# A change to a kernel

A Trainium2 kernel in raw Bass. Each change is traced through the code before it is run; then its result is given, and at the end why.

## The inputs

From the reference program:

~~~python
kernel_name = 'mk_recurrent_d1_jaxref_r8_1e2448'
~~~

The reference program's inputs, by name, type and shape:

~~~text
L0_attn_hidden_states: float32 [2, 512, 512]
L0_attn_in_proj_w: float32 [18560, 512]
L0_attn_conv_w: float32 [10240, 1, 4]
L0_attn_conv_b: float32 [10240]
L0_attn_dt_bias: float32 [128]
L0_attn_D: float32 [128]
L0_attn_norm_w: float32 [8192]
L0_attn_out_proj_w: float32 [512, 8192]
L0_ffn_w1: int32 [5504, 64]
L0_ffn_s1: float32 [11008]
L0_ffn_w2: int32 [5504, 64]
L0_ffn_s2: float32 [11008]
L0_ffn_w3: int32 [5504, 64]
L0_ffn_s3: float32 [11008]
~~~

## The kernel

This version passes the check below. Parts that the changes do not touch are left out, as marked.

~~~python
from contextlib import ExitStack
import concourse.bass as bass
from concourse import mybir
ALU = mybir.AluOpType
ACT = mybir.ActivationFunctionType
F32 = mybir.dt.float32
R32 = mybir.dt.float32r
I32 = mybir.dt.int32
P = 128
SEQS, SEQ, DIM = 2, 512, 512
KT = DIM // P
HEADS, HD = 128, 64
GROUPS, CHUNK = 8, 128
INTER = HEADS * HD
GCH = INTER // GROUPS
HALF = GCH // 2
GH = HEADS // GROUPS
NC = SEQ // CHUNK
TT = SEQS * SEQ // P
CONVS = GCH // P + 2
TILES = GCH // P
BODIES = SEQS * GROUPS
NQ = 4
Q_DT, Q_DEC, Q_CS, Q_CD = range(NQ)
EPS = 1e-5
DT_MIN, DT_MAX = 0.001, 100.0
HIDDEN = 1376
MT = HIDDEN // P
MREST = HIDDEN - MT * P
LM_BUFS = 4
SH = 4
Q_BUFS = (2, 1, 1)
LN_TILES = [(0, 2), (2, 4), (4, 8)]
X_POS = [0, 2, 4, 5, 6, 7, 8, 9]
BC_POS = [1, 3]
class Body:
    def __init__(self, n, seq, group):
        self.n, self.seq, self.group = n, seq, group
    def plus(self, d):
        m = self.seq + d
        if m == self.seq:
            return self
        return Body(self.n + d, m % SEQS, self.group + m // SEQS if m // SEQS else self.group)
    def exists(self):
        return not isinstance(self.n, int) or 0 <= self.n < BODIES
    def is_number(self, n):
        return isinstance(self.n, int) and self.n == n
def at(body, k, d):
    k += d
    return body.plus(k // TILES), k % TILES
def wait(eng, sem, count):
    if isinstance(count, int) and count <= 0:
        return
    eng.wait_ge(sem, count)
FILL, DRAIN = Body(-1, 1, -1), Body(BODIES, 0, GROUPS)
# ... lines 56 to 65 left out
def paired(n):
    return TILES // 2 <= n < TILES * (BODIES - 1) + TILES // 2
def group_exists(group):
    return not isinstance(group, int) or 0 <= group < GROUPS
def gate_piece(body, k):
    if body.seq == 1 and k >= 2:
        group, pos = body.group + 1, k - 2
    elif body.seq == 0 and k < 2:
        group, pos = body.group, k + 6
    else:
        return []
    return [(group, pos)] if group_exists(group) else []
def out_piece(body, k):
    return [(body.group, k)] if body.seq == 0 and body.exists() else []
def bc_piece(body, k):
    nx = body.plus(1)
    first = 3 if nx.seq else 2
    return [(nx, 1 if k == 4 else 0)] if k in (first, 4) and nx.exists() else []
def split_mm(pe, dst, terms):
    for i, (a_hi, a_lo, b_hi, b_lo) in enumerate(terms):
        pe.matmul(dst, a_hi, b_hi, start=(i == 0), stop=False)
        pe.matmul(dst, a_hi, b_lo, start=False, stop=False)
        mm = pe.matmul(dst, a_lo, b_hi, start=False, stop=(i == len(terms) - 1))
    return mm
def by_head(ap):
    return ap.rearrange("p (c j d) -> p c j d", j=2, d=HD)
def per_token(hp, q, k, chunks):
    return (hp[:, q, k, :].rearrange("p (j c) -> p c j", j=2)[:, 0:chunks, :].unsqueeze(3)
            .broadcast_to((P, chunks, 2, HD)))
def build(nc, x, w_conv, w_gate, w_out, w_dt, conv_p, norm_p, head_p, consts, w1q, w1s, w3q, w3s,
# ... lines 96 to 98 left out
    cs_d = nc.dram_tensor("cs_d", (SEQS, HEADS, SEQ), F32).ap()
    e_d = nc.dram_tensor("e_d", (SEQS, HEADS, SEQ), F32).ap()
    hp_d = nc.dram_tensor("hp_d", (SEQS, P, NQ, GROUPS, TILES, 2 * NC), F32).ap()
    mamba_d = nc.dram_tensor("mamba_d", (TT, P, DIM), F32).ap()
    with ExitStack() as ctx:
        def sem(name):
            return ctx.enter_context(nc.semaphore(name))
        def alloc(stack, name, shape, dt=F32):
            return stack.enter_context(nc.sbuf_tensor(name, [P] + shape, dt))
# ... lines 108 to 181 left out
        bank = [ctx.enter_context(nc.psum_tensor(f"bank{i}", [P, 512], F32)) for i in range(8)]
# ... lines 183 to 201 left out
        pa = sem("pa")
        pd = sem("pd")
        dt_done, wg_done = sem("dt_done"), sem("wg_done")
        qt_tr = sem("qt_tr")
# ... lines 206 to 235 left out
        min_done, exp_done, sc_done = sem("min_done"), sem("exp_done"), sem("sc_done")
# ... lines 237 to 261 left out
        def sums(body):
            return ps_x if body.is_number(BODIES - 1) else ps_g
        half = [slice(NC * b, NC * (b + 1)) for b in range(SEQS)]
        def token_steps(eng, b):
            eng.wait_ge(pa, (N_SOFT + N_EXPS) * b + N_SOFT)
            eng.wait_ge(pd, N_PD * b + 1)
            eng.tensor_tensor(qt[Q_DT][:, half[b], :], qt[Q_DT][:, half[b], :], ecs[:, half[b], :],
                              ALU.add).then_inc(dt_done, 1)
            eng.wait_ge(dt_done, 3 * b + 1)
            eng.tensor_scalar(qt[Q_DT][:, half[b], :], qt[Q_DT][:, half[b], :], DT_MIN, DT_MAX, ALU.max,
                              ALU.min).then_inc(dt_done, 1)
            eng.wait_ge(dt_done, 3 * b + 2)
            eng.tensor_scalar(qt[Q_CD][:, half[b], :], qt[Q_DT][:, half[b], :], heads[:, 2:3], None,
                              ALU.mult).then_inc(dt_done, 1)
        block = ctx.enter_context(nc.Block())
        N_SOFT = 3
        N_EXPS = NC + 1
        N_PD = 1 + NC
        def gate_raw_tile(group, pos):
            return [raw_g[:, :], raw_o[:, :], gate[:, 2, :], gate[:, 3, :]][pos] if group == 0 and pos < 4 else raw_g[:, :]
        def wait_gate_piece(eng, group, pos):
            if group == 0 and pos < 4:
                eng.wait_ge(gate0_in[pos], 16)
            else:
                eng.wait_ge(rawg_in, 16 * (8 * group + pos - 3))
        def bc_tile(body, i):
            return b_t[:, :] if i == 0 else c_t[:, body.seq, :]
        def bc_raw(body):
            if body.n == 0:
                return lm[3][:, 0:NC, :].rearrange("p c l -> p (c l)")
            return raw_g[:, :] if body.seq else raw_o[:, :]
        def sq_tile(kp):
            return sq_sum[:, :] if kp == 0 else gate[:, kp % 4, :]
        def gate_bank(body, k):
            return ps_g if body.exists() else (ps_y if k == 6 else ps_x)
        def wait_hp(eng, body):
            if body.n == 0:
                eng.wait_ge(hp0_ev, NQ)
            else:
                eng.wait_ge(hp_in[body.seq], 16 * (body.group + body.seq))
        def store_out(sp, t):
            sp.wait_ge(r2_done, t + 1)
            h = col_parts(t)[0]
            sp.dma_start(out_t[t][:, h], fh[:, t % 2, h]).then_inc(o_out[t % 2], 16)
# ... lines 306 to 309 left out
            def load_hp(body):
                wait(sp, st_done, TILES * (body.n - 1))
                sp.dma_start(hp[body.seq][:, :, :, :], hp_d[body.seq, :, :, body.group]).then_inc(hp_in[body.seq], 16)
# ... lines 313 to 369 left out
            def load_x(kx):
                wait(sp, wlo_x, kx - 1)
                sp.dma_start(raw_x[:, kx % 2, :], w_conv[0, X_POS[kx]]).then_inc(rawx_in[kx % 2], 16)
            def load_gate(pos):
                if pos < 4:
                    sp.dma_start(gate_raw_tile(0, pos), w_gate[0, pos]).then_inc(gate0_in[pos], 16)
                else:
                    sp.wait_ge(wlo_g, 1 if pos == 4 else pos)
                    sp.dma_start(raw_g[:, :], w_gate[0, pos]).then_inc(rawg_in, 16)
# ... lines 379 to 397 left out
            def load_up(m, k, m_rows, parts=(0, 1)):
                for i in parts:
                    wq, ws = ((w1q, w1s), (w3q, w3s))[i]
                    kb = k % Q_BUFS[i]
                    wait(sp, flo_done[i], m + 1 - Q_BUFS[i])
                    v = [up_cols(t, m_rows) for t in (q_raw[i][kb], q_s[i][kb])]
                    sp.dma_start(v[0], wq[:, :, bass.ds(m * P, m_rows)]).then_inc(q_in[i][kb], 16)
                    sp.dma_start(v[1], ws[:, :, bass.ds(m * P, m_rows)]).then_inc(q_in[i][kb], 16)
            def load_down(m, m_rows):
                wait(sp, flo_done[2], m)
                sp.dma_start(q_raw[2][0][0:m_rows, :], w2q[bass.ds(m * P, m_rows), :]).then_inc(q_in[2][0], 16)
                sp.dma_start(q_s[2][0][0:m_rows, :], w2s[bass.ds(m * P, m_rows), :]).then_inc(q_in[2][0], 16)
            def ahead(s):
                if s == 4:
                    sp.wait_ge(xp_done, TILES * BODIES)
                    load_up(0, 0, P)
                if s == 5:
                    load_up(1, 1, P, (0,))
                    load_down(0, P)
                if s == 7:
                    load_up(1, 1, P, (1,))
# ... lines 419 to 422 left out
            def load_q(m, k, rows):
                load_up(m, k, rows)
                load_down(m - 1, P)
# ... lines 426 to 441 left out
        def _(pe):
            def fp32_chunks(dst, lhs, rhs, chunks):
                for c in chunks:
                    mm = pe.matmul(dst[:, c * P:(c + 1) * P], lhs(c), rhs(c), start=True, stop=True)
                return mm
            def project_bc(bd, i):
                pe.wait_ge(wlo_b, 2 * bd.n + i + 1)
                t = slice(bd.seq * SEQ, (bd.seq + 1) * SEQ)
                split_mm(pe, ps_g[:, :], [
                    (conv_hi[2][:, q, :], conv_lo[2][:, q, :], xn_hi[:, q, t], xn_lo[:, q, t])
                    for q in range(KT)]).then_inc(bp_done, 1)
            def y_off(body, k):
                n = TILES * body.n + k
                pv, kp = at(body, k, -1)
                if pv.exists():
                    pe.wait_ge(st_done, n)
                    pe.wait_ge(y1_done, n - 1 if paired(n) and k % 2 else n)
                    fp32_chunks(ps_y, lambda c: state[:, c - 1, :], lambda c: c_t[:, pv.seq, c * P:(c + 1) * P],
                                range(1, NC)).then_inc(yo_done, 1)
# ... lines 461 to 470 left out
            def diag(n, dst):
                pe.wait_ge(xdt_done, n + 1)
                pe.wait_ge(sc_done, n + 1)
                for c in range(NC):
                    for j in range(2):
                        mm = pe.matmul(dst[HD * j:HD * j + HD, c * P:(c + 1) * P],
                                       xdt[n % 2][:, c * P + HD * j:c * P + HD * j + HD],
                                       lm[n % LM_BUFS][:, NC * j + c, :], start=True, stop=True)
                mm.then_inc(yd_done, 1)
            def two_diags(body, k):
                n = TILES * body.n + k
                pe.wait_ge(t0_done, n)
                diag(n - 1, ps_y)
                pe.wait_ge(xw_done, n + 1)
                diag(n, ps_x)
            def y_diag(body, k):
                n = TILES * body.n + k
                if body.exists():
                    if n == 0:
                        pe.wait_ge(pa, N_SOFT + N_EXPS + 1)
                        pe.wait_ge(pd, N_PD + 1)
                    wait(pe, t0_done, n)
                    diag(n, ps_y)
                    state_mm(body, k)
# ... lines 495 to 586 left out
            def turn_x(body, k):
                n = TILES * body.n + k
                bd, k1 = at(body, k, 1)
                if bd.exists():
                    pe.wait_ge(xs_done, TILES * bd.n + k1 + 1)
                    wait(pe, st_done, n + 1)
                    for c in range(NC):
                        mm = pe.transpose(ps_x[:, c * P:(c + 1) * P], xt[:, k1 % 4, c * P:(c + 1) * P], ident[:, :])
                    mm.then_inc(tx_done, 1)
            def step(body, k):
                y_off(body, k)
                conv(body, k)
                if paired(TILES * body.n + k) and k % 2 == 0:
                    state_mm(body, k)
                    gate_mm(body, k)
                    out_mm(body, k)
                elif paired(TILES * body.n + k):
                    two_diags(body, k)
                    gate_mm(body, k)
                    state_mm(body, k)
                    out_mm(body, k)
                elif body.is_number(BODIES - 1) and k == 5:
                    gate_mm(body, k)
                    y_diag(body, k)
                    out_mm(body, k)
                elif body.is_number(BODIES - 1) and k in (6, 7):
                    out_mm(body, k)
                    y_diag(body, k)
# ... lines 615 to 618 left out
                    up(0, 0, P, 0, k - 6)
                elif body.is_number(0) and k == 2:
                    y_diag(body, k)
                    gate_mm(body, k)
                elif body.is_number(0) and k == 3:
                    second_values()
                    y_diag(body, k)
# ... lines 626 to 635 left out
            def turn(t):
                pe.wait_ge(xn_done, t + 1)
                wait(pe, xnlo_done, t - 3)
                for k in range(KT):
                    mm = pe.transpose(bank[4 + t % 4][:, k * P:(k + 1) * P], x_in[:, t, k * P:(k + 1) * P], ident[:, :])
                mm.then_inc(xnt_done, 1)
# ... lines 642 to 651 left out
            def turn_q(b):
                for q in range(NQ):
                    for c in range(NC):
                        mm = pe.transpose(qt_bank[q][:, c * P:(c + 1) * P], qt[q][:, NC * b + c, :], ident[:, :])
                    mm.then_inc(qt_tr, 1)
            def second_values():
                pe.wait_ge(wg_done, 4)
                pe.wait_ge(qt_ev, NQ)
                turn_q(1)
# ... lines 661 to 668 left out
            pe.wait_ge(pa, 1)
            pe.wait_ge(pd, 1)
            conv(FILL, 5)
            for t in range(NC, TT):
# ... lines 673 to 709 left out
            def tile(m, k, rows):
                for b in range(SEQS):
                    for i in range(2):
                        up(m, k, rows, b, i)
# ... lines 714 to 732 left out
        def _(act):
            def round_x(body, k):
                bd, kx = at(body, k, 4)
                if bd.exists():
                    m = TILES * bd.n + kx
                    act.wait_ge(rawx_in[kx % 2], 16 * (TILES // 2 * bd.n + kx // 2 + 1))
                    wait(act, xp_done, m - 1)
                    act.activation(conv_hi[kx % 2][:, :, :], raw_x[:, kx % 2, :].rearrange("p (k j) -> p k j", k=KT),
                                   ACT.Copy).then_inc(whi_x, 1)
# ... lines 742 to 753 left out
            def round_bc(body, k):
                for bd, i in bc_piece(body, k):
                    act.wait_ge(rawb_in, 16 * (2 * bd.n + i + 1))
                    wait(act, bp_done, 2 * bd.n + i)
                    act.activation(conv_hi[2][:, :, :], bc_raw(bd).rearrange("p (k j) -> p k j", k=KT),
                                   ACT.Copy).then_inc(whi_b, 1)
            def round_gate(body, k):
                for group, pos in gate_piece(body, k):
                    wait_gate_piece(act, group, pos)
                    wait(act, gate_done, 2 * TILES * (group - 1) + TILES + (4 if pos < 4 else 8))
                    act.activation(gate_hi[pos // 4][:, pos % 4, :], raw_g[:, :], ACT.Copy).then_inc(whi_g, 1)
# ... lines 765 to 781 left out
            def weights(body, k):
                round_x(body, k)
                raw_bc(body, k)
                round_bc(body, k)
                round_gate(body, k)
                round_out(body, k)
# ... lines 788 to 798 left out
            def silu_gate(bd, kg):
                m = TILES * bd.n + kg
                act.wait_ge(gev_done, m + 1)
                act.activation(gate[:, kg % 4, :], gate[:, kg % 4, :], ACT.Silu).then_inc(gs_done, 1)
            def silu_x(bd, kx):
                m = TILES * bd.n + kx
                act.wait_ge(taps_x, 3 * m + 3)
                wait(act, y1_done, m - 3)
                act.activation(xt[:, kx % 4, :], z[:, kx % 2, :], ACT.Silu).then_inc(xs_done, 1)
# ... lines 808 to 816 left out
            def silu_bc(nx, i):
                act.wait_ge(taps_b, 3 * (2 * nx.n + i) + 3)
                act.activation(bc_tile(nx, i), bc_tile(nx, i), ACT.Silu).then_inc(bs_done, 1)
# ... lines 820 to 839 left out
            def late_silu(body, k):
                bd, kx = at(body, k, 3)
                if bd.exists():
                    silu_x(bd, kx)
            def work_b(body, k):
                raw_x_conv(body, k)
                rest(body, k)
# ... lines 847 to 868 left out
            def step(body, k):
                work_a(body, k)
                weights(body, k)
                work_b(body, k)
            def round_xn(b):
                for t in range(NC * b, NC * b + NC):
                    act.wait_ge(xnt_done, t + 1)
                    act.activation(xn_hi[:, :, t * P:(t + 1) * P],
                                   bank[4 + t % 4][:, :].rearrange("p (k j) -> p k j", k=KT), ACT.Copy
                                   ).then_inc(xnhi_done, 1)
            def softplus(b, src):
                soft_exp(b, src)
                soft_ln(b)
# ... lines 882 to 890 left out
            def soft_ln(b):
                act.wait_ge(pa, (N_SOFT + N_EXPS) * b + 2)
                act.activation(ecs[:, half[b], :], soft[:, half[b], :], ACT.Ln, bias=1.0).then_inc(pa, 1)
            def send_sums(b):
                act.wait_ge(pd, N_PD * (b + 1))
                act.dma_start(cs_d[b].rearrange("h (c l) -> h c l", c=NC), qt[Q_CS][:, half[b], :]).then_inc(cs_out[b], 16)
            def decays(b):
                act.activation(ecs[:, half[b], :], qt[Q_CS][:, half[b], :], ACT.Exp).then_inc(pa, 1)
                for c in range(NC * b, NC * b + NC):
                    act.activation(qt[Q_DEC][:, c, :], qt[Q_CS][:, c, :], ACT.Exp, bias=qt[Q_CS][:, c, CHUNK - 1:CHUNK],
                                   scale=-1.0).then_inc(pa, 1)
                act.wait_ge(pa, (N_SOFT + N_EXPS) * b + N_SOFT + 1)
                act.dma_start(e_d[b].rearrange("h (c l) -> h c l", c=NC), ecs[:, half[b], :]).then_inc(e_out[b], 16)
            def stage_hp(b):
                if b:
                    act.wait_ge(hp_out, 16 * b)
                for q in (Q_CS, Q_CD):
                    act.wait_ge(qt_tr, NQ * b + q + 1)
                    act.activation(stage[:, q, :, :, :].rearrange("p g k (j c) -> p c (g k) j", c=NC),
                                   qt_bank[q][:, :].rearrange("p (c u j) -> p c u j", c=NC, j=2),
                                   ACT.Copy, scale=-1.0 if q == Q_CS else 1.0).then_inc(qt_ev, 1)
            def first_hp():
                for q in range(NQ):
                    act.wait_ge(qt_tr, q + 1)
                    act.activation(hp[0][:, q, :, :].rearrange("p k (j c) -> p c k j", c=NC),
                                   qt_bank[q][:, :].rearrange("p (c g k j) -> p g c k j", c=NC, g=GROUPS, j=2)[:, 0],
                                   ACT.Copy, scale=-1.0 if q == Q_CS else 1.0).then_inc(hp0_ev, 1)
            act.dma_start(ident[:, :], consts[0]).then_inc(ident_in, 16)
            act.wait_ge(x_in_s[NC - 1], 16)
            act.dma_start(heads[:, :], head_p).then_inc(small_in, 16)
            act.dma_start(cw_all[:, :, :, :], conv_p).then_inc(small_in, 16)
            act.dma_start(mask[:, :], consts[1]).then_inc(small_in, 16)
            act.dma_start(nw_all[:, :, :], norm_p).then_inc(small_in, 16)
            act.wait_ge(wdt_in, 16)
            act.activation(wdt_hi[:, :, :], wdt_raw[:, :, :], ACT.Copy).then_inc(wdt_s, 1)
            round_xn(0)
            round_bc(FILL, 2)
            round_x(FILL, 4)
            round_x(FILL, 5)
            softplus(0, ps_a)
            raw_bc(FILL, 4)
            round_bc(FILL, 4)
            raw_x_conv(FILL, 5)
            round_x(FILL, 6)
            send_sums(0)
            round_xn(1)
            decays(0)
            act.wait_ge(dmm_done, 1)
            for j in range(2):
                o = slice(HD * j, HD * j + HD)
                act.activation(dc_all[o, :, :], ps_x[o, o].rearrange("p (g k) -> p g k", g=GROUPS), ACT.Copy
                               ).then_inc(dc_done, 1)
            raw_bc(FILL, 5)
            silu_bc(Body(0, 0, 0), 0)
            raw_x_conv(FILL, 6)
            first_hp()
            silu_bc(Body(0, 0, 0), 1)
            silu_x(Body(0, 0, 0), 0)
            silu_x(Body(0, 0, 0), 1)
            gate_raw(FILL, 6)
            round_x(FILL, 7)
            work_a(FILL, 7)
            raw_x_conv(FILL, 7)
            gate_raw(FILL, 7)
            stage_hp(0)
            soft_exp(1, ps_y)
            def send_hp(k):
                for b in range(SEQS):
                    if k == 2 * b + 1:
                        act.wait_ge(qt_ev, NQ * (b + 1))
                        act.dma_start(hp_d[b], stage[:, :, :, :, :]).then_inc(hp_out, 16)
            def first_steps(body, k):
                if k in (1, 2):
                    raw_x_conv(body, k)
                    round_x(body, k)
                if k == 2:
                    send_sums(1)
                    decays(1)
                if k == 3:
                    stage_hp(1)
                else:
                    work_a(body, k)
                if k in (0, 3):
                    raw_x_conv(body, k)
                    round_x(body, k)
                if k == 0:
                    soft_ln(1)
                if k == 3:
                    work_a(body, k)
                round_bc(body, k)
                round_gate(body, k)
                round_out(body, k)
                rest(body, k)
                send_hp(k)
            def step(body, k):
                if body.n == 0 and k < 4:
                    first_steps(body, k)
                else:
                    work_a(body, k)
                    weights(body, k)
                    work_b(body, k)
            def unpack(m, k, h, rows, parts):
                for i in parts:
                    act.wait_ge(val_done[i], m + 1)
                    if i < 2:
                        wait(act, up_done, 2 * m - 2)
                        act.activation(up_hi[i][k][:, :, 0:rows],
                                       up_cols(q_s[i][k % Q_BUFS[i]], rows),
                                       ACT.Copy).then_inc(fhi_done[i], 1)
                    else:
                        act.activation(w2_hi[0:rows, m, :], q_s[i][0][0:rows, :], ACT.Copy).then_inc(fhi_done[i], 1)
            def ahead(s):
                if s == 5:
                    act.wait_ge(bs_done, 2 * BODIES)
                    act.wait_ge(wlo_g, 8 * GROUPS)
                    act.wait_ge(wlo_o, TILES * GROUPS)
                if s in (5, 6):
                    unpack(0, 0, 0, P, UP[s - 5:s - 4])
            def drain(k):
                if k == 1:
                    unpack(1, 1, 0, P, UP)
            over_bodies(act, step, ahead, drain=drain)
            act.wait_ge(acc_done, NC * BODIES)
            unpack(0, 0, 0, P, DOWN)
            def silus_up(m, k, rows):
                for b in range(SEQS):
                    act.wait_ge(up_done, 2 * m + b + 1)
                    wait(act, fm_done, 2 * m + b - 1)
                    act.activation(fa[0:rows, b, :], bank[4 * k + 2 * b][0:rows, :], ACT.Silu).then_inc(fs_done, 1)
            def hidden(m, k, rows):
                for b in range(SEQS):
                    act.wait_ge(fm_done, 2 * m + b + 1)
                    act.activation(h_hi[0:rows, m, b * SEQ:(b + 1) * SEQ], fh[0:rows, b, :],
                                   ACT.Copy).then_inc(hhi_done, 1)
            staggered(act, unpack, hidden, silus_up)
            for t in range(TT):
                for i, h in enumerate(col_parts(t)):
                    act.wait_ge(dn_done, t + i + 1)
                    if t == 0:
                        act.wait_ge(hlo_done, 2 * (MT + 1))
                    wait(act, o_out[t % 2], 16 * (t // 2))
                    src = bank[4 + t % 4] if i == 0 else bank[0]
                    act.activation(fh[:, t % 2, h], src[:, h], ACT.Silu).then_inc(g_done, 1)
            act.wait_ge(r2_done, TT + 1)
            act.dma_start(out_t[TT - 1][:, DIM // 2:DIM], fh[:, (TT - 1) % 2, DIM // 2:DIM]).then_inc(o_out[(TT - 1) % 2], 16)
        @block.vector
        def _(dve):
            def taps(bd, pos, dst, src, ready, done, i):
                dve.wait_ge(ready, i + 1)
                for d in range(1, 4):
                    if d > 1:
                        dve.wait_ge(done, 3 * i + d - 1)
                    dve.scalar_tensor_tensor(dst[:, d:SEQ], src[:, 0:SEQ - d], cw_all[:, bd.group, pos, 3 - d:4 - d],
                                             dst[:, d:SEQ], ALU.mult, ALU.add).then_inc(done, 1)
            def mask_gm(body, k):
                n = TILES * body.n + k
                nx = body.plus(1)
                if k == 7 and nx.exists():
                    dve.wait_ge(gm_mm, nx.n + 1)
                    wait(dve, sc_done, n + 1)
                    dve.tensor_tensor(gm[:, :, :], ps_g[:, :].rearrange("p (c l) -> p c l", c=NC),
                                      mask[:, :].unsqueeze(1).broadcast_to((P, NC, CHUNK)), ALU.mult
                                      ).then_inc(gm_done, 1)
            def smallest(body, k):
                bd, kr = at(body, k, 2)
                if bd.exists():
                    m = TILES * bd.n + kr
                    if kr == 0:
                        wait_hp(dve, bd)
                    dve.wait_ge(row_in[m % LM_BUFS], 16 * (m // LM_BUFS + 1))
                    dve.scalar_tensor_tensor(lm[m % LM_BUFS][:, :, :],
                                             hp[bd.seq][:, Q_CS, kr, :].unsqueeze(2).broadcast_to((P, 2 * NC, CHUNK)),
                                             -1.0, lm[m % LM_BUFS][:, :, :], ALU.mult, ALU.min).then_inc(min_done, 1)
            def scores(body, k):
                bd, k1 = at(body, k, 1)
                if bd.exists():
                    m = TILES * bd.n + k1
                    dve.wait_ge(exp_done, m + 1)
                    if k1 == 0:
                        dve.wait_ge(gm_done, bd.n + 1)
                    lm_c = lm[m % LM_BUFS][:, :, :].rearrange("p (j c) l -> p j (c l)", j=2)
                    dve.scalar_tensor_tensor(lm_c, lm_c, 1.0, gm[:, :, :].rearrange("p c l -> p (c l)").unsqueeze(1)
                                             .broadcast_to((P, 2, SEQ)), ALU.mult, ALU.mult).then_inc(sc_done, 1)
            def step(body, k):
                n = TILES * body.n + k
                nx = body.plus(1)
                pv, kp = at(body, k, -1)
                before = body.plus(-1)
                if k == 1 and before.exists():
                    dve.wait_ge(ss_mm, before.n + 1)
                    wait(dve, rv_done, before.n)
                    if body.exists():
                        dve.tensor_reduce(tok_sum[:, :], sums(before)[:, :].rearrange("p (c j) -> p c j", c=NC),
                                          mybir.AxisListType.X, ALU.add).then_inc(red_done, 1)
                        dve.wait_ge(red_done, before.n + 1)
                    dve.tensor_scalar(rstd_sum[:, :], tok_sum[:, :] if body.exists() else sums(before)[:, 0:NC], EPS,
                                      None, ALU.add).then_inc(rs_done, 1)
                if body.exists():
                    dve.wait_ge(tx_done, n + 1)
                    if k == 0:
                        wait_hp(dve, body)
                    wait(dve, yd_done, n - 1)
                    dve.tensor_tensor(by_head(xdt[n % 2][:, :]), by_head(ps_x[:, :]),
                                      per_token(hp[body.seq], Q_DT, k, NC), ALU.mult).then_inc(xdt_done, 1)
                    wait(dve, st_mm, n)
                    dve.tensor_tensor(by_head(xw[:, :]), by_head(ps_x[:, 0:(NC - 1) * P]),
                                      per_token(hp[body.seq], Q_DEC, k, NC - 1), ALU.mult).then_inc(xw_done, 1)
                if pv.exists():
                    dve.wait_ge(yo_done, n)
                    dve.wait_ge(ec_in[kp % 2], 32 * (TILES // 2 * pv.n + kp // 2 + 1))
                    dve.tensor_tensor(ec[kp % 2][:, :], ps_y[:, P:NC * P], ec[kp % 2][:, :], ALU.mult
                                      ).then_inc(t0_done, 1)
                if k == 0 and body.exists():
                    dve.wait_ge(bt_mm, body.n + 1)
                    wait(dve, st_mm, n)
                    dve.tensor_copy(b_tok[:, :, :], ps_g[:, :].rearrange("p (c n) -> p c n", c=NC)
                                    ).then_inc(bt_done, 1)
                mask_gm(body, k)
                if k in (4, 5) and nx.exists():
                    taps(nx, BC_POS[k - 4], bc_tile(nx, k - 4), ps_g, tap0_b, taps_b, 2 * nx.n + k - 4)
                if k == 2 and before.exists():
                    dve.wait_ge(rv_done, before.n + 1)
                    dve.wait_ge(o_done, TILES * (before.n + 1))
                    dve.wait_ge(zero_done, 1)
                    wait(dve, acc_done, NC * before.n)
                    for c in range(NC):
                        t = NC * before.seq + c
                        dve.scalar_tensor_tensor(acc[:, t, :], ps_o[c][:, :], rstd[:, c:c + 1], acc[:, t, :],
                                                 ALU.mult, ALU.add).then_inc(acc_done, 1)
                if n == 1:
                    token_steps(dve, 1)
                elif n == 2:
                    smallest(body, 1)
                elif n == 3:
                    stage_hp(1)
                    smallest(body, 2)
                    smallest(body, 3)
                else:
                    smallest(body, k)
                crowded = (k == 2 and before.exists()) or (k in (4, 5) and nx.exists()) or n in (1, 2, 3)
                if not crowded:
                    scores(body, k)
                def inner(ky, src):
                    m = TILES * body.n + ky
                    dve.wait_ge(yd_done, m + 1)
                    wait(dve, lo_done, m - 1)
                    wait(dve, sq_done, m - 1)
                    dve.scalar_tensor_tensor(yt[:, ky % 2, :], xt[:, ky % 4, :], dc_all[:, body.group, ky:ky + 1],
                                             src[:, :], ALU.mult, ALU.add).then_inc(y1_done, 1)
                def taps_x_conv():
                    bd, kx = at(body, k, 3)
                    if bd.exists():
                        taps(bd, X_POS[kx], z[:, kx % 2, :], ps_a, tap0_x, taps_x, TILES * bd.n + kx)
                if body.exists() and not paired(n):
                    inner(k, ps_y)
                elif paired(n) and k % 2:
                    inner(k - 1, ps_y)
                    inner(k, ps_x)
                    taps_x_conv()
                if body.exists():
                    dve.wait_ge(st_mm, n + 1)
                    wait(dve, yo_done, n)
                    dve.tensor_copy(state[:, 0, :], ps_x[:, 0:P]).then_inc(st0_done, 1)
                    for c in range(1, NC - 1):
                        dve.wait_ge((st0_done, st1_done)[c - 1], n + 1 if c == 1 else 2 * n + 2)
                        for j in range(2):
                            o = slice(HD * j, HD * j + HD)
                            ins = dve.scalar_tensor_tensor(
                                state[:, c, o], state[:, c - 1, o], hp[body.seq][:, Q_CD, k, NC * j + c:NC * j + c + 1],
                                ps_x[:, c * P + HD * j:c * P + HD * j + HD], ALU.mult, ALU.add)
                            if c == 1:
                                ins.then_inc(st1_done, 1)
                    ins.then_inc(st_done, 1)
                if not (paired(n) and k % 2):
                    taps_x_conv()
                if n == 1:
                    cumulate(1)
                if crowded:
                    scores(body, k)
            def moments(g):
                for t in range(*LN_TILES[g]):
                    dve.wait_ge(x_in_s[t], 16)
                    dve.bn_stats(bn[:, t, :], x_in[:, t, :]).then_inc(bn_done, 1)
            def combine(g):
                first, end = LN_TILES[g]
                for t in range(first, end):
                    dve.wait_ge(bn_done, first + t + 1)
                    dve.bn_aggr(mv[:, t, :], bn[:, t, :]).then_inc(bn_done, 1)
            def norm(g):
                dve.wait_ge(lnr_done, 2 * g + 2)
                for t in range(*LN_TILES[g]):
                    dve.tensor_scalar(x_in[:, t, :], x_in[:, t, :], mv[:, t, 0:1], ln_r[:, t:t + 1], ALU.subtract,
                                      ALU.mult).then_inc(xn_done, 1)
            def low_xn(b):
                for t in range(NC * b, NC * b + NC):
                    dve.wait_ge(xnhi_done, t + 1)
                    o = slice(t * P, (t + 1) * P)
                    dve.tensor_tensor(xn_lo[:, :, o], bank[4 + t % 4][:, :].rearrange("p (k j) -> p k j", k=KT),
                                      xn_hi[:, :, o].bitcast(F32), ALU.subtract).then_inc(xnlo_done, 1)
            def relu_dt(b, src):
                dve.wait_ge(pa, (N_SOFT + N_EXPS) * b + 1)
                dve.tensor_scalar(qt[Q_DT][:, half[b], :].rearrange("p c l -> p (c l)"), src[:, :],
                                  heads[:, 0:1], 0.0, ALU.add, ALU.max).then_inc(pd, 1)
            def cumulate(b):
                dve.wait_ge(dt_done, 3 * (b + 1))
                for c in range(NC * b, NC * b + NC):
                    dve.tensor_tensor_scan(qt[Q_CS][:, c, :], ones[:, :], qt[Q_CD][:, c, :], 0.0, ALU.mult,
                                           ALU.add).then_inc(pd, 1)
            def stage_hp(b):
                if b:
                    dve.wait_ge(hp_out, 16 * b)
                for q in (Q_DT, Q_DEC):
                    dve.wait_ge(qt_tr, NQ * b + q + 1)
                    if b == 0:
                        dve.wait_ge(hp0_ev, q + 1)
                    dve.tensor_copy(stage[:, q, :, :, :].rearrange("p g k (j c) -> p c (g k) j", c=NC),
                                    qt_bank[q][:, :].rearrange("p (c u j) -> p c u j", c=NC, j=2)).then_inc(qt_ev, 1)
            first = Body(0, 0, 0)
            moments(0)
            combine(0)
            moments(1)
            norm(0)
            combine(1)
            norm(1)
            dve.wait_ge(wdt_s, 1)
            dve.tensor_tensor(wdt_lo[:, :, :], wdt_raw[:, :, :], wdt_hi[:, :, :].bitcast(F32),
                              ALU.subtract).then_inc(wdtlo_s, 1)
            low_xn(0)
            moments(2)
            combine(2)
            dve.wait_ge(small_in, 16 * 4)
            dve.wait_ge(ident_in, 16)
            dve.memset(ones[:, :], 1.0)
            dve.tensor_copy(d_row[:, :], heads[:, 1:2].broadcast_to((P, P))).then_inc(pick_done, 1)
            for j in range(2):
                dve.tensor_copy(pick[:, j, :], ident[:, :].rearrange("p (t j) -> p j t", j=2)[:, j, :]
                                ).then_inc(pick_done, 1)
            relu_dt(0, ps_a)
            norm(2)
            token_steps(dve, 0)
            cumulate(0)
            taps(first, BC_POS[0], bc_tile(first, 0), ps_g, tap0_b, taps_b, 0)
            taps(first, X_POS[0], z[:, 0, :], ps_a, tap0_x, taps_x, 0)
            low_xn(1)
            taps(first, BC_POS[1], bc_tile(first, 1), ps_g, tap0_b, taps_b, 1)
            taps(first, X_POS[1], z[:, 1, :], ps_a, tap0_x, taps_x, 1)
            smallest(FILL, 6)
            mask_gm(FILL, 7)
            stage_hp(0)
            scores(FILL, 7)
            taps(first, X_POS[2], z[:, 0, :], ps_a, tap0_x, taps_x, 2)
            smallest(FILL, 7)
            relu_dt(1, ps_y)
            dve.wait_ge(dc_done, 2)
            def unpack(m, k, h, rows, parts):
                for i in parts:
                    if isinstance(m, int) and m == 0:
                        dve.wait_ge(sh_in, 16)
                    if i < 2:
                        kb = k % Q_BUFS[i]
                        dve.wait_ge(q_in[i][kb], 32 * (h + 1) if Q_BUFS[i] > 1 else 32 * (m + 1))
                        q, sc = up_cols(q_raw[i][kb], rows), up_cols(q_s[i][k % Q_BUFS[i]], rows)
                        dve.tensor_scalar(q, q, sh[:, 0, 0:1], sh[:, 1, 0:1], ALU.logical_shift_left,
                                          ALU.arith_shift_right).then_inc(nib_done[i], 1)
                        dve.wait_ge(nib_done[i], m + 1)
                        dve.scalar_tensor_tensor(sc, q, 1.0, sc, ALU.mult, ALU.mult).then_inc(val_done[i], 1)
                    else:
                        dve.wait_ge(q_in[i][0], 32 * (m + 1))
                        for c in range(SH):
                            q = q_raw[i][0][0:rows, :].rearrange("p (j c) -> p c j", c=SH)[:, c, :]
                            dve.tensor_scalar(q, q, sh[0:rows, 0, c:c + 1], sh[0:rows, 1, c:c + 1],
                                              ALU.logical_shift_left, ALU.arith_shift_right).then_inc(nib_done[i], 1)
                        dve.wait_ge(nib_done[i], SH * m + SH)
                        dve.scalar_tensor_tensor(q_s[i][0][0:rows, :], q_raw[i][0][0:rows, :], 1.0,
                                                 q_s[i][0][0:rows, :], ALU.mult, ALU.mult).then_inc(val_done[i], 1)
            def ahead(s):
                if s in (5, 6):
                    unpack(0, 0, 0, P, UP[s - 5:s - 4])
            def drain(k):
                if k == 1:
                    unpack(1, 1, 0, P, UP)
            over_bodies(dve, step, ahead, drain=drain)
            unpack(0, 0, 0, P, DOWN)
            def hidden(m, k, rows):
                for b in range(SEQS):
                    dve.wait_ge(fs_done, 2 * m + b + 1)
                    wait(dve, hlo_done, 2 * m + b - 1)
                    dve.tensor_tensor(fh[0:rows, b, :], bank[4 * k + 2 * b + 1][0:rows, :], fa[0:rows, b, :],
                                      ALU.mult).then_inc(fm_done, 1)
            staggered(dve, unpack, hidden)
            for t in range(TT):
                for i, h in enumerate(col_parts(t)):
                    dve.wait_ge(g_done, t + i + 1)
                    dve.wait_ge(s_in[t % 2], 32 * (t // 2 + 1))
                    dve.tensor_tensor(fh[:, t % 2, h], fh[:, t % 2, h], fa[:, t % 2, h], ALU.mult).then_inc(r1_done, 1)
                    dve.wait_ge(r1_done, t + i + 1)
                    dve.scalar_tensor_tensor(fh[:, t % 2, h], fh[:, t % 2, h], 1.0, q_s[t % 2][0][:, h], ALU.mult,
                                             ALU.add).then_inc(r2_done, 1)
        @block.gpsimd
        def _(pool):
            pool.memset(neg_half[:, :], -0.5).then_inc(init_p, 1)
            pool.memset(one[:, :], 1.0).then_inc(init_p, 1)
            def deviation(g):
                t = slice(*LN_TILES[g])
                pool.wait_ge(bn_done, 2 * LN_TILES[g][1])
                pool.tensor_scalar(ln_r[:, t], mv[:, t, 1], EPS, None, ALU.add).then_inc(lnr_done, 1)
                if g == 0:
                    pool.wait_ge(init_p, 1)
                pool.wait_ge(lnr_done, 2 * g + 1)
                pool.tensor_tensor(ln_r[:, t], ln_r[:, t], neg_half[:, t], ALU.pow).then_inc(lnr_done, 1)
            def weigh(b):
                pool.wait_ge(pa, (N_SOFT + N_EXPS) * (b + 1))
                pool.wait_ge(pd, N_PD * (b + 1))
                pool.tensor_tensor(qt[Q_DEC][:, half[b], :], qt[Q_DEC][:, half[b], :], qt[Q_DT][:, half[b], :],
                                   ALU.mult).then_inc(wg_done, 1)
                pool.tensor_copy(qt[Q_CD][:, half[b], :],
                                 ecs[:, half[b], CHUNK - 1:CHUNK].broadcast_to((P, NC, CHUNK))).then_inc(wg_done, 1)
            def low_x(kx):
                pool.wait_ge(whi_x, kx + 1)
                pool.tensor_tensor(conv_lo[kx % 2][:, :, :], raw_x[:, kx % 2, :].rearrange("p (k j) -> p k j", k=KT),
                                   conv_hi[kx % 2][:, :, :].bitcast(F32), ALU.subtract).then_inc(wlo_x, 1)
            def low_bc(i):
                pool.wait_ge(whi_b, i + 1)
                pool.tensor_tensor(conv_lo[2][:, :, :], bc_raw(Body(0, 0, 0)).rearrange("p (k j) -> p k j", k=KT),
                                   conv_hi[2][:, :, :].bitcast(F32), ALU.subtract).then_inc(wlo_b, 1)
            def split_gate(pos):
                wait_gate_piece(pool, 0, pos)
                pool.tensor_copy(gate_hi[pos // 4][:, pos % 4, :], gate_raw_tile(0, pos)).then_inc(whi_g, 1)
                pool.wait_ge(whi_g, pos + 1)
                pool.tensor_tensor(gate_lo[pos // 4][:, pos % 4, :], gate_raw_tile(0, pos),
                                   gate_hi[pos // 4][:, pos % 4, :].bitcast(F32), ALU.subtract).then_inc(wlo_g, 1)
            def low_y(body, k):
                n = TILES * body.n + k
                kp = at(body, k, -1)[1]
                pool.wait_ge(hi_done, n)
                wait(pool, o_done, n - 2)
                pool.tensor_tensor(y_lo[:, kp % 2, :], yt[:, kp % 2, :], y_hi[:, kp % 2, :].bitcast(F32),
                                   ALU.subtract).then_inc(lo_done, 1)
            def step(body, k):
                n = TILES * body.n + k
                pv, kp = at(body, k, -1)
                before = body.plus(-1)
                if k == 1 and before.exists():
                    pool.wait_ge(rs_done, before.n + 1)
                    wait(pool, acc_done, NC * before.n)
                    pool.tensor_tensor(rstd[:, :], rstd_sum[:, :], neg_half[:, 0:NC], ALU.pow).then_inc(rv_done, 1)
                chain_late = paired(n) and k % 2
                def gated():
                    pool.wait_ge(t0_done, n)
                    pool.wait_ge(y1_done, n)
                    pool.tensor_tensor(yt[:, kp % 2, P:SEQ], yt[:, kp % 2, P:SEQ], ec[kp % 2][:, :], ALU.add
                                       ).then_inc(add_done, 1)
                    pool.wait_ge(gs_done, n)
                    pool.wait_ge(add_done, n)
                    pool.tensor_tensor(yt[:, kp % 2, :], yt[:, kp % 2, :], gate[:, kp % 4, :], ALU.mult
                                       ).then_inc(yg_done, 1)
                def sum_sq():
                    pool.wait_ge(sq_done, n)
                    wait(pool, sqa_done, (TILES - 1) * pv.n + kp - 1)
                    pool.tensor_tensor(sq_sum[:, :], sq_sum[:, :], sq_tile(kp), ALU.add).then_inc(sqa_done, 1)
                if pv.exists() and not chain_late:
                    gated()
                bd, kx = at(body, k, 4)
                if bd.exists():
                    pool.wait_ge(whi_x, TILES * bd.n + kx + 1)
                    pool.tensor_tensor(conv_lo[kx % 2][:, :, :],
                                       raw_x[:, kx % 2, :].rearrange("p (k j) -> p k j", k=KT),
                                       conv_hi[kx % 2][:, :, :].bitcast(F32), ALU.subtract).then_inc(wlo_x, 1)
                if paired(n) and k == 0:
                    sum_sq()
                if n == 2:
                    weigh(1)
                for bd, i in bc_piece(body, k):
                    pool.wait_ge(whi_b, 2 * bd.n + i + 1)
                    pool.tensor_tensor(conv_lo[2][:, :, :], bc_raw(bd).rearrange("p (k j) -> p k j", k=KT),
                                       conv_hi[2][:, :, :].bitcast(F32), ALU.subtract).then_inc(wlo_b, 1)
                if n == 1:
                    pool.wait_ge(pd, SEQS * N_PD)
                for group, pos in gate_piece(body, k):
                    pool.wait_ge(whi_g, 8 * group + pos + 1)
                    pool.tensor_tensor(gate_lo[pos // 4][:, pos % 4, :], raw_g[:, :],
                                       gate_hi[pos // 4][:, pos % 4, :].bitcast(F32), ALU.subtract).then_inc(wlo_g, 1)
                for group, pos in out_piece(body, k):
                    pool.wait_ge(whi_o, TILES * group + pos + 1)
                    pool.tensor_tensor(wout_lo[pos // 4][:, pos % 4, :], raw_o[:, :],
                                       wout_hi[pos // 4][:, pos % 4, :].bitcast(F32), ALU.subtract).then_inc(wlo_o, 1)
                if chain_late:
                    gated()
                low_first = (body.is_number(BODIES - 1) and k >= 5) or body.is_number(BODIES) or chain_late
                if low_first and pv.exists():
                    low_y(body, k)
                if pv.exists() and kp > 0 and body.exists() and not (paired(n) and k == 0):
                    sum_sq()
                if pv.exists() and not low_first:
                    low_y(body, k)
                if k == 6 and body.is_number(0):
                    pool.wait_ge(hp_out, 16 * SEQS)
                    pool.wait_ge(qt_tr, NQ * SEQS)
                    pool.memset(acc[:, :, :], 0.0).then_inc(zero_done, 1)
            deviation(0)
            deviation(1)
            split_gate(0)
            low_bc(0)
            low_x(0)
            deviation(2)
            pool.wait_ge(pd, N_PD)
            low_bc(1)
            low_x(1)
            split_gate(1)
            split_gate(2)
            weigh(0)
            split_gate(3)
            low_x(2)
            split_gate(4)
            low_x(3)
            split_gate(5)
            def unpack(m, k, h, rows, parts):
                for i in parts:
                    pool.wait_ge(fhi_done[i], m + 1)
                    if i < 2:
                        pool.tensor_tensor(up_lo[i][k][:, :, 0:rows], up_cols(q_s[i][k % Q_BUFS[i]], rows), up_hi[i][k][:, :, 0:rows].bitcast(F32),
                                           ALU.subtract).then_inc(flo_done[i], 1)
                    else:
                        pool.tensor_tensor(w2_lo[0:rows, m, :], q_s[i][0][0:rows, :], w2_hi[0:rows, m, :].bitcast(F32),
                                           ALU.subtract).then_inc(flo_done[i], 1)
            def ahead(s):
                if s in (5, 6):
                    unpack(0, 0, 0, P, UP[s - 5:s - 4])
            def drain(k):
                if k == 2:
                    unpack(1, 1, 0, P, UP)
            over_bodies(pool, step, ahead, drain=drain)
            unpack(0, 0, 0, P, DOWN)
            pool.wait_ge(mamba_out, 16 * SEQS)
            def hidden(m, k, rows):
                for b in range(SEQS):
                    t = slice(b * SEQ, (b + 1) * SEQ)
                    pool.wait_ge(hhi_done, 2 * m + b + 1)
                    pool.tensor_tensor(h_lo[0:rows, m, t], fh[0:rows, b, :], h_hi[0:rows, m, t].bitcast(F32),
                                       ALU.subtract).then_inc(hlo_done, 1)
            staggered(pool, unpack, hidden)
def up_cols(t, rows):
    return t[:, :].rearrange("p (k j) -> p k j", k=KT)[:, :, 0:rows]
def over_tiles(eng, tile, first=1):
    if first == 1:
        tile(1, 1, P)
    with eng.Fori(1, MT // 2) as i:
        for k in range(2):
            tile(i * 2 + k, k, P)
    tile(MT, MT % 2, MREST)
def col_parts(t):
    return [slice(0, DIM // 2), slice(DIM // 2, DIM)] if t == TT - 1 else [slice(0, DIM)]
UP, DOWN = (0, 1), (2,)
def staggered(eng, unpack, hidden, early=None):
    if early:
        early(0, 0, P)
    hidden(0, 0, P)
    with eng.Fori(1, MT // 2) as i:
        for k in range(2):
            unpack(i * 2 + k, k, i, P, UP)
            if early:
                early(i * 2 + (k - 1), 1 - k, P)
            unpack(i * 2 + (k - 1), 1 - k, i, P, DOWN)
            hidden(i * 2 + (k - 1), 1 - k, P)
    unpack(MT, MT % 2, MT // 2, MREST, UP)
    if early:
        early(MT - 1, (MT - 1) % 2, P)
    unpack(MT - 1, (MT - 1) % 2, 0, P, DOWN)
    hidden(MT - 1, (MT - 1) % 2, P)
    if early:
        early(MT, MT % 2, MREST)
    unpack(MT, MT % 2, 0, MREST, DOWN)
    hidden(MT, MT % 2, MREST)
def kernel(**inputs):
    import numpy as np
    import concourse.bacc as bacc
    from concourse.bass_utils import run_bass_kernel_spmd as run
    a = {k[3:]: np.asarray(v) for k, v in inputs.items()}
    keep = np.ascontiguousarray
    wt = a["attn_in_proj_w"].T
    g_w = wt[:, 0:INTER]
    x_w = wt[:, INTER:2 * INTER].reshape(DIM, GROUPS, 8, P)
    b_w = wt[:, 2 * INTER:2 * INTER + GROUPS * P].reshape(DIM, GROUPS, 1, P)
    c_w = wt[:, 2 * INTER + GROUPS * P:2 * INTER + 2 * GROUPS * P].reshape(DIM, GROUPS, 1, P)
    def conv_order(x, b, c, axis):
        parts = np.split(x, 8, axis)
        return np.concatenate([parts[0], b, parts[1], c] + parts[2:], axis)
    w_conv = conv_order(x_w, b_w, c_w, 2).reshape(KT, P, GROUPS, CONVS, P).transpose(2, 3, 1, 0, 4)
    w_gate = g_w.reshape(KT, P, GROUPS, 2, HALF).transpose(2, 3, 0, 1, 4)
    w_out = a["attn_out_proj_w"].T.reshape(GROUPS, 8, P, DIM)
    w_dt = wt[:, 2 * INTER + 2 * GROUPS * P:].reshape(KT, P, HEADS).transpose(1, 0, 2)
    cwb = np.concatenate([a["attn_conv_w"][:, 0, :], a["attn_conv_b"][:, None]], 1)
    cx = cwb[0:INTER].reshape(GROUPS, 8, P, 5)
    cb = cwb[INTER:INTER + GROUPS * P].reshape(GROUPS, 1, P, 5)
    cc = cwb[INTER + GROUPS * P:].reshape(GROUPS, 1, P, 5)
    conv_p = conv_order(cx, cb, cc, 1).transpose(2, 0, 1, 3)
    norm_p = a["attn_norm_w"].reshape(GROUPS, 8, P).transpose(2, 0, 1)
    neg_a = -np.arange(1, HEADS + 1, dtype=np.float32)
    head_p = np.stack([a["attn_dt_bias"], a["attn_D"], neg_a], 1)
    consts = np.stack([np.eye(P, dtype=np.float32), np.triu(np.ones((P, P), np.float32))])
    def up(w, s):
        q = w.reshape(HIDDEN, KT, 64).transpose(2, 1, 0)
        sc = s.reshape(HIDDEN, KT, 2).transpose(2, 1, 0)
        return (np.broadcast_to(q[None], (2, 64, KT, HIDDEN)).reshape(P, KT, HIDDEN),
                np.broadcast_to(sc[:, None], (2, 64, KT, HIDDEN)).reshape(P, KT, HIDDEN))
    w1q, w1s = up(a["ffn_w1"], a["ffn_s1"])
    w3q, w3s = up(a["ffn_w3"], a["ffn_s3"])
    rows = a["ffn_w2"].shape[0]
    w2q = np.broadcast_to(a["ffn_w2"][:, None], (rows, 2, 64)).reshape(DIM, HIDDEN).T
    w2s = np.broadcast_to(a["ffn_s2"][:, None], (2 * rows, 64)).reshape(DIM, HIDDEN).T
    low = (np.arange(P)[:, None] + HIDDEN * np.arange(DIM)[None, :]) // 64 % 2
    shifts = np.stack([np.where(low, 28, 0), np.where(low, 28, 4)]).astype(np.int32)
    ins = dict(x=a["attn_hidden_states"], w_conv=w_conv.reshape(GROUPS, CONVS, P, DIM),
               w_gate=w_gate.reshape(GROUPS, 8, P, DIM), w_out=w_out, w_dt=w_dt, conv_p=conv_p, norm_p=norm_p,
               head_p=head_p, consts=consts, w1q=w1q, w1s=w1s, w3q=w3q, w3s=w3s, w2q=w2q, w2s=w2s, shifts=shifts)
    nc = bacc.Bacc("TRN2", target_bir_lowering=False, num_devices=1)
    arrays, args = {}, {}
    for name, v in ins.items():
        arrays[name + "_dram"] = v = keep(v)
        args[name] = nc.dram_tensor(name + "_dram", v.shape, mybir.dt.from_np(v.dtype), kind="ExternalInput").ap()
    args["out"] = nc.dram_tensor("out_dram", (SEQS, SEQ, DIM), F32, kind="ExternalOutput").ap()
    build(nc, **args)
    return run(nc, [arrays], core_ids=[0]).results[0]["out_dram"]
~~~

## The check

Each version is built for the chip and then run in the instruction-level simulator with its race detector on. The run must end, and the outputs must be finite and agree with the reference within bounds. A version can fail by a data race, a semaphore race, a deadlock, NaN or inf, wrong values, a read of memory that it has not written, or a refusal by the build. The simulator fills memory that was never written with NaN and refuses most reads of bytes that still belong to an earlier tile.

## Change 1, to the kernel above

~~~diff
--- before.py
+++ after.py
@@ -1118,7 +1118,7 @@
                         dve.scalar_tensor_tensor(acc[:, t, :], ps_o[c][:, :], rstd[:, c:c + 1], acc[:, t, :],
                                                  ALU.mult, ALU.add).then_inc(acc_done, 1)
                 if n == 1:
-                    token_steps(dve, 1)
+                    pass
                 elif n == 2:
                     smallest(body, 1)
                 elif n == 3:
@@ -1163,7 +1163,7 @@
                     ins.then_inc(st_done, 1)
                 if not (paired(n) and k % 2):
                     taps_x_conv()
-                if n == 1:
+                if n == 2:
                     cumulate(1)
                 if crowded:
                     scores(body, k)
@@ -1365,7 +1365,7 @@
                     pool.tensor_tensor(conv_lo[2][:, :, :], bc_raw(bd).rearrange("p (k j) -> p k j", k=KT),
                                        conv_hi[2][:, :, :].bitcast(F32), ALU.subtract).then_inc(wlo_b, 1)
                 if n == 1:
-                    pool.wait_ge(pd, SEQS * N_PD)
+                    token_steps(pool, 1)
                 for group, pos in gate_piece(body, k):
                     pool.wait_ge(whi_g, 8 * group + pos + 1)
                     pool.tensor_tensor(gate_lo[pos // 4][:, pos % 4, :], raw_g[:, :],
~~~

### Trace

1. Hunks.
 - DVE, `n == 1`: `token_steps(dve, 1)` becomes `pass`. It touched qt[Q_DT], qt[Q_CD], ecs, heads, and `dt_done` 4..6.
 - DVE: `cumulate(1)` moves from the tail of n = 1 to the tail of n = 2. It touches ones, qt[Q_CD], qt[Q_CS], and `pd` 7..10.
 - Pool, n = 1: `pool.wait_ge(pd, SEQS * N_PD)`, that is pd >= 10, is replaced by `token_steps(pool, 1)`, ahead of the gate and out pieces.

2. Values. N_SOFT = 3, N_EXPS = 5, N_PD = 5. For b = 1, `token_steps` waits pa >= 11 and pd >= 6, then dt_done >= 4 and >= 5. pd = 6 is `relu_dt(1, ps_y)` in the DVE prologue. `soft_ln(1)` is issued by ScalarE in step 0 and increments pa. Both precede any need for Pool step 1, so Pool is not blocked here by its own later work.

3. Are the operands legal on Pool? qt, ecs and heads are used as SBUF tensors; Pool's `weigh` already works on qt and ecs, and the heads DMA lands in SBUF. No PSUM operand enters, which the Trainium skill's PSUM page would forbid. `tensor_scalar` and `tensor_tensor` are already issued on Pool. The shapes are unchanged.

4. Does each read have its writer ordered? Q_DT half 1 comes from `relu_dt(1)`, covered by pd >= 6. ecs half 1 comes from `soft_ln(1)`, covered by pa >= 11. heads: DVE passed `dve.wait_ge(small_in, 16 * 4)` before `relu_dt`, so pd >= 6 carries it. Within Pool, each op that depends on an earlier one follows a dt_done wait for that earlier one, so these are sufficient.

5. dt_done now has two incrementing engines. Could Pool's wait for 4 be met by DVE's increments? DVE supplies only 1..3. `cumulate(0)` waits dt_done >= 3 before it raises pd, and `relu_dt(1)` follows it on the strict-FIFO DVE, so pd >= 6 puts Pool's increments after all three. `cumulate(1)` waits for 6, the full total. No semaphore race arises.

6. Later consumers. ScalarE's `send_sums(1)` waits pd >= 10, which follows dt_done 6. Hence `decays(1)`, overwriting ecs half 1, comes after Pool's read. Pool's `weigh(1)` at n = 2 waits pa >= 16 and pd >= 10 before it touches Q_DEC and Q_CD, so its overwrite of Q_CD follows the scans.

7. Does the later scan make a cycle? ScalarE step 2 runs `raw_x_conv`, `round_x`, then blocks at pd >= 10 until DVE reaches the tail of n = 2. DVE must get there without anything ScalarE issues afterwards.
 - `scores` at n = 1 needs exp_done 3. The prologue `scores(FILL, 7)` needs exp_done 1, and `work_a(FILL, 7)` looks like the call supplying it, so work_a(1) should supply the third. It is issued before step 2, though work_a's body is left out.
 - `smallest(body, 1)` needs row_in for m = 3, not a ScalarE exponent of this step.
 - `taps_x_conv` at n = 2 has kx = 5 and waits tap0_x >= 6; `raw_x_conv(body, 2)` stands before `send_sums(1)`.
 - `inner(2, ps_y)` needs yd_done 3, lo_done 1 and sq_done 1. PE's diag needs sc_done 3, from the end of DVE step 1. `low_y` at Pool step 1 waits hi_done 1, apparently from rest(1).
 - `scores` at n = 2 needs exp_done 4, probably from work_a(2), after the block; but `cumulate(1)` is printed before the crowded `scores`. That order is what avoids a cycle.

8. Pool before its own steps: `gated()` at n = 1 needs t0_done 1 and y1_done 1, both earlier than the DVE n = 2 tail. The conv_lo subtraction with kx = 5 is issued before `token_steps`, so PE's conv for step 2 is fed. At n = 2, conv_lo needs whi_x 7, and `round_x(body, 2)` precedes `send_sums(1)`. `weigh(1)` then waits only on DVE and ScalarE. PE's `second_values` at step 3 waits wg_done 4 from it, and DVE's `stage_hp(1)` sits at n = 3. The order is feasible.

9. What did the removed pd >= 10 wait guard? Directly after it Pool writes gate_lo[1][:, 3, :], wout_lo[0][:, 1, :] and y_lo, now possibly before the scans read ones and Q_CD. By name none is shared with the scans. The allocations are left out, so an overlay cannot be excluded; the visible overlay guard, before the acc memset, is separate (`hp_out`, `qt_tr`) and untouched. The arithmetic is unchanged, though Pool's rounding path is not described.

10. Weighing. No printed line gives a race or a cycle. The riskiest new access is Pool's read-modify-write of Q_DT and its read of ecs, closed by `eng.wait_ge(pd, N_PD * b + 1)` and the pa wait, with dt_done 6 closing the scan. Residual risk is the unseen allocation and work_a/rest, so a race or a deadlock comes next. The forecast is a pass.

Verdict before the run: it passes the check (chance of passing: 76 in 100).

### Result

The version passed the check. It also gave the right result on a Trainium2 chip.

## Why change 1 passed

A near version failed with a data race:

~~~text
RaceCondition: Single-core race (core 0)
READ(lm0) without proper synchronization with prior op WRITE(lm0) which is DVE instruction #119, but this READ is only synchronized with DVE instructions through #112.
Prior Instruction I-16694 : DVE TensorScalarPtr wait:S[row_in0]>=32 out=[dt.float32@lm0_set:[[1024, 128], [1, 1024]]] in=[dt.float32@hp0_set+160:[[256, 128], [1, 8], [0, 128]], -1, dt.float32@lm0_set:[[1024, 128], [1, 1024]]] op0=AluOpType.mult reverse0=False op1=AluOpType.min reverse1=False apply_transpose=False is_tensor_scalar_addr=False is_scalar_tensor_tensor=True is_tensor_tensor_scan=False negate_second_output=False  update:S[min_done]++1
[cut]
~~~

From that version to this one:

~~~diff
--- before.py
+++ after.py
@@ -1118,5 +1118,7 @@
                         dve.scalar_tensor_tensor(acc[:, t, :], ps_o[c][:, :], rstd[:, c:c + 1], acc[:, t, :],
                                                  ALU.mult, ALU.add).then_inc(acc_done, 1)
-                if n == 2:
+                if n == 1:
+                    pass
+                elif n == 2:
                     smallest(body, 1)
                 elif n == 3:
~~~

The rule comes from the code: `min_done` is a running count, so each tile may raise it once. The easiest place to break was the `if n == 1:` chain. Removing `token_steps(dve, 1)` together with its branch would send n = 1 to `else: smallest(body, k)`. The `pass` under `if n == 1:` keeps that from happening.

The near version lacks exactly those lines. There, n = 1 runs `smallest(body, 1)` (m = 3), and n = 2 runs it again. `min_done` goes 3 after n = 0, then 4, then 5, while m = 4 is only written at n = 3. The message names that write: lm0, `row_in0` >= 32, and hp0 offset 160 = 2·64 + 4·8, so Q_CS with kr = 4. The reader is likely ScalarE's exponent, whose left-out wait for a fifth `min_done` the duplicate would meet.

The moved work holds as well. `eng.wait_ge(pd, N_PD * b + 1)` is pd >= 6 and the pa wait is 11, so Pool follows `relu_dt(1, ps_y)` and `soft_ln(1)`. `dve.wait_ge(dt_done, 3 * (b + 1))` is 6, so the scans follow all of Pool's steps.

The trace in hindsight. Steps 4 to 6 decided it: pd 6, pa 11, dt_done 6, then pd 10 and pa 16 recount correctly. Step 7 adds that `cumulate(1)` stands before the crowded `scores`.

The gap is in the first hunk. Step 1 records `pass`, but no step asks where n = 1 would go without that branch, so the `min_done` count that broke the near version was not examined. Step 8's account of `gated()` leaves out its `gs_done` wait.

Step 7 rested on a guess about work_a and rest, and step 9 left a possible overlay open. The result settles both for this version: no deadlock and no race was reported, and the chip gave the right result.

To carry over. When work under one arm of an if/elif chain moves to another engine, check which arm that step takes afterwards. An `else` that raises a counting semaphore can run once too often and let a later tile's wait pass early.
